# A change to a kernel

A Trainium2 kernel in raw Bass. Each change is traced through the code before it is run; then its result is given, and at the end why.

## The inputs

The reference program's inputs, by name, type and shape:

~~~text
x: float32 [64, 64, 256]
ctx_2048: float32 [64, 64, 256]
itok_BxS_0_1023: int32 [64, 64]
mask_BxS2_bk0: bool [64, 64]
L0_ffn_gate_w: float32 [32, 256]
L0_ffn_gate_bias: float32 [32]
L0_ffn_w1: float32 [32, 256, 128]
L0_ffn_w2: float32 [32, 128, 256]
L0_ffn_w3: float32 [32, 256, 128]
L0_ffn_shared_gate: float32 [256, 256]
L0_ffn_shared_up: float32 [256, 256]
L0_ffn_shared_down: float32 [256, 256]
L1_xattn_Wh: float32 [2, 128, 128]
L1_xattn_wg_w: float32 [256, 256]
L1_xattn_wo_w: float32 [256, 256]
L1_xattn_gn_gamma: float32 [256]
L1_xattn_gn_beta: float32 [256]
L1_ffn_in_gamma: float32 [256]
L1_ffn_in_beta: float32 [256]
L1_ffn_agg_w: float32 [256, 256]
L1_ffn_agg_b: float32 [256]
L1_ffn_pn_gamma: float32 [256]
L1_ffn_pn_beta: float32 [256]
L1_ffn_d1_w: float32 [256, 1024]
L1_ffn_d1_b: float32 [1024]
L1_ffn_d2_w: float32 [1024, 256]
L1_ffn_d2_b: float32 [256]
L1_ffn_bc_w: float32 [256, 256]
L1_ffn_bc_b: float32 [256]
L1_ffn_gate_w: float32 [256, 256]
L1_ffn_gate_b: float32 [256]
L1_ffn_out_gamma: float32 [256]
L1_ffn_out_beta: float32 [256]
L2_xattn_W_kvc: float32 [256, 64]
L2_xattn_W_dq: float32 [256, 96]
L2_xattn_W_uq: float32 [96, 2048]
L2_xattn_W_qr: float32 [96, 1024]
L2_xattn_W_uk: float32 [64, 2048]
L2_xattn_W_kr: float32 [64, 64]
L2_xattn_W_uv: float32 [64, 2048]
L2_xattn_W_o: float32 [2048, 256]
L2_ffn_w1: float32 [704, 256]
L2_ffn_w2: float32 [704, 256]
L2_ffn_w3: float32 [256, 704]
L3_xattn_gamma: float32 []
L3_ffn_gate_w: float32 [8, 256]
L3_ffn_w1: float32 [8, 256, 176]
L3_ffn_w2: float32 [8, 176, 256]
L3_ffn_w3: float32 [8, 256, 176]
L3_ffn_sw1: float32 [256, 176]
L3_ffn_sw2: float32 [176, 256]
L3_ffn_sw3: float32 [256, 176]
~~~

## The kernel

This version passes the check below. Parts that the changes do not touch are left out, as marked.

~~~python
from contextlib import ExitStack
import numpy as np
import concourse.bass as bass
from concourse import mybir
ALU = mybir.AluOpType
ACT = mybir.ActivationFunctionType
AX = mybir.AxisListType
F32 = mybir.dt.float32
BF16 = mybir.dt.bfloat16
I32 = mybir.dt.int32
U32 = mybir.dt.uint32
U8 = mybir.dt.uint8
F32R = mybir.dt.float32r
P = 128
B, S, D = 64, 64, 256
N = B * S
NT = N // P
DK = D // P
# ... lines 19 to 30 left out
H3 = 8
DQ3 = S // H3
E3, HID3, TOP3, SCALE3 = 8, 176, 2, 2.5
HH3 = HID3 // 2
BUF3, ROWS3 = 4, 4 * DQ3
BASE3, TOP_ROW3 = (0, P // 2), P // 2 - 2
# ... lines 37 to 51 left out
def settle(eng, passed):
    eng.sem_inc(passed, 1)
# ... lines 54 to 60 left out
CONSTS = {}
# ... lines 62 to 69 left out
    def put(name, v, rows=slice(0, P)):
# ... lines 71 to 82 left out
    gam = (1.0 - 2.0 ** (-5.0 - np.arange(H1, dtype=np.float32))).astype(np.float32)
# ... lines 84 to 91 left out
    low = (np.arange(G0)[None, :] < np.arange(G0)[:, None]).astype(np.float32)
# ... lines 93 to 114 left out
def whole(ap):
    return ap.bitcast(F32)
def at_tile(ap, t):
    return ap[:, bass.ds(t, 1), :].rearrange("p a n -> p (a n)")
# ... lines 119 to 140 left out
def finish_stats(nc, c, ch, cols, shift=None):
# ... lines 142 to 150 left out
        last = nc.tensor.transpose(bank[:, k * P:(k + 1) * P], src[:, k * P:(k + 1) * P], c.ident)
# ... lines 152 to 154 left out
        self.space, self.at = space, 0
    def take(self, rows, a, b):
        part = self.space[0:rows, self.at:self.at + a * b]
        self.at += a * b
        return part.rearrange("p (a b) -> p a b", a=a)
def stage_l0_attention(nc, c):
    with ExitStack() as ctx:
        sb = lambda n, sh, dt=F32: ctx.enter_context(nc.sbuf_tensor(n, sh, dt))
        CTX, LEAD, KR, R, CH = 10, 3, 6, 3, 4
        PER = NT // CH
# ... lines 165 to 173 left out
        k_parts = sb("k_parts_a", [P, KR, 2, D], F32R)
# ... lines 175 to 412 left out
def stage_l0_ffn(nc, c):
    with ExitStack() as ctx:
        sb = lambda n, sh, dt=F32: ctx.enter_context(nc.sbuf_tensor(n, sh, dt))
        NE, LATE, R, GROUP, HALF = NT * E0, NT // 2, 3, 4, NT // 2 * E0
# ... lines 417 to 433 left out
        high = sb("high", [P, NE], BF16); low = sb("low", [P, NE], BF16)
# ... lines 435 to 617 left out
                v.tensor_tensor(c.x[:, t, :], down(t), c.x[:, t, :], ALU.add).then_inc(s["x_done"], 1)
# ... lines 619 to 753 left out
        sb = lambda n, sh, dt=F32: ctx.enter_context(nc.sbuf_tensor(n, sh, dt))
# ... lines 755 to 765 left out
        turned = lambda g: c.bank[2 + g % 2][:, 0:P]
# ... lines 767 to 782 left out
            def gather(g):
                wait(pool, "feat_ready", g + 1 - XG)
                wait(pool, "hid_ready", g + 1 - XG)
                nc.gpsimd.indirect_dma_start(
                    out=xg[:, g % XG, :], out_offset=None, in_=c.xn_rows[:, :],
                    in_offset=bass.IndirectOffsetOnAxis(ap=idx[:, g:g + 1], axis=0),
                ).then_inc(s[gathered[g % XG]], 16)
# ... lines 790 to 855 left out
            def copy(g):
                act.wait_ge(s["turned_ready"], g + 1)
                wait(act, "down_ready", g - 1)
                act.copy(hT[:, g % 2, :], turned(g)).then_inc(s["hT_ready"], 1)
# ... lines 860 to 881 left out
            def finish(g):
                dve.wait_ge(s["down_ready"], g + 1)
                for a in range(2):
                    wait(dve, f"added{a}", 16 * (g + 1 - Y))
                v.tensor_copy(y[:, g % Y, :], out(g)).then_inc(s["y_ready"], 1)
# ... lines 887 to 891 left out
def stage_l1_scores(nc, c):
    with ExitStack() as ctx:
        sb = lambda n, sh, dt=F32: ctx.enter_context(nc.sbuf_tensor(n, sh, dt))
# ... lines 895 to 898 left out
        MR = 2
# ... lines 900 to 909 left out
        PIECES = [(0, 1), (1, 2), (2, WIDE)] + [(WIDE * g, WIDE * g + WIDE) for g in range(1, GR)]
# ... lines 911 to 914 left out
        slot = lambda u: PIECES[u][0] // WIDE % MR
# ... lines 916 to 1013 left out
        def _(dve):
# ... lines 1015 to 1027 left out
            def quantize(n):
                src = raw12[:, n, :] if n < 2 else raw3[:, :, :].rearrange("p a b -> p (a b)")
                dst = c.w12[:, n, :] if n < 2 else c.w3[:, :, :].rearrange("p a b -> p (a b)")
                low = below[:, 0:DK * HID2 if n < 2 else FT2 * D]
# ... lines 1032 to 1076 left out
def stage_l1_mix(nc, c):
    with ExitStack() as ctx:
        sb = lambda n, sh, dt=F32: ctx.enter_context(nc.sbuf_tensor(n, sh, dt))
        PAIRS, RING = NT // 2, 3
# ... lines 1081 to 1088 left out
        cols = lambda p: slice(2 * p, 2 * p + 2)
        mixed = lambda p: c.bank[p % 3]
        turned = lambda p: c.bank[3 + p % 2]
# ... lines 1092 to 1172 left out
        def _(dve):
            ch, sch = Chain(dve, s["mix_chain"]), Chain(dve, s["stat_chain"])
            v = nc.vector
            def stats(p):
                dve.wait_ge(s["mixed_ready"], p + 1)
                for a, t in enumerate(pair(p)):
                    last = v.bn_stats(bn[:, t, :], mixed(p)[:, a * D:(a + 1) * D])
                ch.link(last)
                for t in pair(p):
                    last = v.bn_aggr(mv[:, t, :], bn[:, t, :])
                ch.link(last)
                v.tensor_scalar(ve[:, cols(p)], mv[:, cols(p), 1], GN_EPS, None, ALU.add).then_inc(s["var_ready"], 1)
# ... lines 1185 to 1188 left out
            def add(p):
                dve.wait_ge(s["out_ready"], p + 1)
                both = c.x[:, cols(p), :].rearrange("p t n -> p (t n)")
                v.tensor_tensor(both, out(p)[:, :], both, ALU.add).then_inc(s["x_done"], 1)
# ... lines 1193 to 1206 left out
def stage_l1_think(nc, c):
    with ExitStack() as ctx:
        sb = lambda n, sh, dt=F32: ctx.enter_context(nc.sbuf_tensor(n, sh, dt))
        M = B
# ... lines 1211 to 1237 left out
        group = lambda g: range(WIDE * g, WIDE * g + WIDE)
        feat = lambda t: c.bank[4 + t % 2][:, 0:D]
        lin = lambda t: c.bank[6 + t % 2][:, 0:D]
        SUMS = (6, 7, 0, 1)
        both = lambda p: c.bank[SUMS[p % 4]][:, :]
# ... lines 1243 to 1247 left out
        def _(sp):
            rows = lambda name: sp.dma_start(row[name][:, :], c.d["f1_" + name].broadcast_to([M, D]))
# ... lines 1250 to 1278 left out
            for g in range(GR):
                wait(sp, "gated_ready", WIDE * (g + 1 - TH))
                for b in range(2):
                    rows = c.think_rows[NT * b + WIDE * g:NT * b + WIDE * g + WIDE, :].unsqueeze(0)
# ... lines 1283 to 1287 left out
        def _(pool):
# ... lines 1289 to 1297 left out
            def rstd(g):
                pool.wait_ge(s["var_ready"], g + 1)
                cols = slice(WIDE * g, WIDE * g + WIDE)
# ... lines 1301 to 1446 left out
        def _(dve):
# ... lines 1448 to 1516 left out
            def front(g):
# ... lines 1518 to 1524 left out
                cols = slice(WIDE * g, WIDE * g + WIDE)
                v.tensor_scalar(ve_g[:, cols], mv_g[:, cols, 1], EPS1, None, ALU.add).then_inc(s["var_ready"], 1)
            def middle(g):
                cols = slice(WIDE * g, WIDE * g + WIDE)
# ... lines 1529 to 1555 left out
def stage_l2_attention(nc, c):
    with ExitStack() as ctx:
        sb = lambda n, sh, dt=F32: ctx.enter_context(nc.sbuf_tensor(n, sh, dt))
# ... lines 1559 to 1575 left out
        def heads(n):
# ... lines 1577 to 1701 left out
        def _(act):
# ... lines 1703 to 1724 left out
            def turned(t, j, n):
# ... lines 1726 to 1775 left out
        def _(dve):
# ... lines 1777 to 1794 left out
                v.tensor_reduce(mx[:, j, heads(n)], sc[:, j, heads(n), :], AX.X, ALU.max).then_inc(s["max_ready"], 1)
            def sums(t, j, n):
# ... lines 1797 to 1799 left out
                v.reciprocal(sm[:, j, heads(n)], sm[:, j, heads(n)]).then_inc(s["sum_ready"], 1)
            def back(t, j):
                dve.wait_ge(s["out_ready"], ready(t))
                v.tensor_tensor(at_tile(c.x, t), bank(j, 2)[:, 0:D], at_tile(c.x, t), ALU.add).then_inc(s["x_done"], 1)
            def stats(t):
                dve.wait_ge(s["x_done"], ready(t))
                v.bn_stats(at_tile(c.bn, t), at_tile(c.x, t))
# ... lines 1807 to 1821 left out
            dve.sem_inc(s["stats_done"], 1)
# ... lines 1823 to 1835 left out
def stage_l2_ternary(nc, c):
    with ExitStack() as ctx:
        sb = lambda n, sh, dt=F32: ctx.enter_context(nc.sbuf_tensor(n, sh, dt))
# ... lines 1839 to 1843 left out
        s = open_sems(nc, ctx, "stat_chain p_xq p_high p_low p_keys p_values p_ones p_stored0 p_stored1 p_loaded m_loaded pad_set wgate_ready wup_ready w3_ready xn_ready feat_ready xhigh_ready "
# ... lines 1845 to 1852 left out
        def turned(j, f):
# ... lines 1854 to 1866 left out
        PARTS = 6
        p_stored = ("p_stored0", "p_stored1")
        def part_of(t, lag):
            n, at = divmod(t - PARTS - lag, 4)
# ... lines 1871 to 1903 stand in the diff
                        "turned_ready down_ready x_done")
            give_credit(pool, s, "hhigh_ready hlow_ready", 2)
            def before():
                nc.gpsimd.tensor_copy(w12[:, 1, :], c.w12[:, 1, :]).then_inc(s["wup_ready"], 1)
                for a in (hhigh, hlow):
                    nc.gpsimd.memset(whole(a[:, :, 5 * P:HW]), 0.0).then_inc(s["pad_set"], 1)
                pool.wait_ge(s["pad_set"], 2)
                pool.wait_ge(s["wup_ready"], 1)
            def x3_low(n):
# ... lines 1913 to 1915 left out
                    pool.wait_ge(s[p_stored[n % 2]], 32 * (n // 2))
                nc.gpsimd.tensor_tensor(parts[:, 1, :], c.xq3[:, n % 2, :], whole(parts[:, 0, :]),
                                        ALU.subtract).then_inc(s["p_low"], 1)
            def fixed_rows(t):
# ... lines 1920 to 1926 stand in the diff
                if t < 2 * BUF3:
                    fixed_rows(t)
                elif t < 2 * BUF3 + 4:
# ... lines 1930 to 1940 stand in the diff
            run(pool, before, step, lambda t, j: None, lambda t, j: None)
        @block.tensor
        def _(pe):
            def features(t, j):
# ... lines 1945 to 1947 left out
            def upward(t, j):
                pe.wait_ge(s["xlow_ready"], ready(t))
                pe.wait_ge(s["x_done"], freed(t))
                chunks = up_chunks(j)
                for n, done in enumerate(("gate_ready", "up_ready")):
                    if t == 0:
                        pe.wait_ge(s[("wgate_ready", "wup_ready")[n]], 1)
                    for k in range(DK):
                        cols = slice(k * P, (k + 1) * P)
                        for part, lhsT in enumerate((xhigh[:, j, cols], xlow[:, j, cols])):
                            for _, hidden, dst in chunks[2 * n:2 * n + 2]:
                                last = nc.tensor.matmul(dst, lhsT, w12[:, n, HID2 * k + hidden.start:HID2 * k + hidden.stop],
                                                        start=(k == 0 and part == 0), stop=(k == DK - 1 and part == 1),
                                                        skip_group_check=True)
# ... lines 1962 to 1967 left out
            def downward(t, j):
                if t == 0:
                    pe.wait_ge(s["w3_ready"], 1)
                for f in range(FT2):
                    if f in (0, 4):
                        pe.wait_ge(s["hlow_ready"], halves(t, f // 4))
                    cols = slice(f * P, (f + 1) * P)
# ... lines 1975 to 1996 left out
        def _(act):
            def feat_copy(t, j):
                act.wait_ge(s["feat_ready"], ready(t))
                act.wait_ge(s["up_ready"], freed(t))
                act.copy(xhigh[:, j, :], feat(j)[:, 0:D]).then_inc(s["xhigh_ready"], 1)
# ... lines 2002 to 2020 left out
            def high(n):
# ... lines 2022 to 2037 left out
        def _(dve):
# ... lines 2039 to 2042 left out
            def x_low(t, j):
                dve.wait_ge(s["xhigh_ready"], ready(t))
                dve.wait_ge(s["up_ready"], freed(t))
                v.tensor_tensor(xlow[:, j, :], feat(j)[:, 0:D], whole(xhigh[:, j, :]), ALU.subtract).then_inc(s["xlow_ready"], 1)
# ... lines 2047 to 2093 left out
            def step_before_last(t, j):
                hidden_low(t, j)
                hidden(t + 1, 1 - j)
                scaled_stats(slice(BUF3, NT - 4))
                add(t, j)
            def last_step(t, j):
# ... lines 2100 to 2137 stand in the diff
            return t * QU + i + 1 + 2 * QU
        def tile_ready(t):
            return t + 1 + BUF
        def wait(eng, sem, count):
            if not (isinstance(count, int) and count <= 0):
                eng.wait_ge(s[sem], count)
# ... lines 2144 to 2150 stand in the diff
            def to(self, ahead):
                return At(self.g + (self.n + ahead) // BUF, (self.n + ahead) % BUF)
            @property
            def t(self):
                return self.g * BUF + self.n
            def exists(self, ahead=0):
                return not isinstance(self.g, int) or 0 <= self.g * BUF + self.n + ahead < NT
# ... lines 2158 to 2165 left out
        def slot(i, r):
            return 4 * (i % 2) + r
        @block.sync
        def _(sp):
            def store(a):
                wait(sp, "low_ready", a.t + 1)
                settle(sp, s["sp_passed"])
                for n in range(2):
                    sp.dma_start(c.q_parts[n, :, bass.ds(a.t * 2 * H3, 2 * H3), :].rearrange("c h l -> h c l"),
                                 whole(parts[:, a.n % 2, n, :])).then_inc(s[stored[a.n % 2]], 16)
# ... lines 2176 to 2189 stand in the diff
                sp.dma_start(vt[:, a.n, :, :], c.d["ctx_cols"][bass.ds(a.t, 1)].rearrange(
                    "a p k n -> p (a k) n")).then_inc(s[vt_loaded[a.n]], 16)
# ... lines 2192 to 2224 stand in the diff
                pool.sem_inc(s[name], 16)
            for name in tile_sems.split():
                pool.sem_inc(s[name], BUF)
            pool.sem_inc(s["used_ready"], 2 * QU)
            for name in ("xq_ready", "high_ready", "low_ready"):
                pool.sem_inc(s[name], AHEAD)
# ... lines 2231 to 2237 stand in the diff
                pool.wait_ge(s[vt_loaded[a.n]], 16 * (a.g + 1))
                settle(pool, s["pool_passed"])
# ... lines 2240 to 2246 stand in the diff
                pool.wait_ge(s["max_turned"], tile_ready(a.t) - BUF)
                settle(pool, s["pool_passed"])
                nc.gpsimd.tensor_copy(mx_high[:, :, :], mx[:, a.n, :, 0, :]).then_inc(s["max_high"], 1)
                pool.wait_ge(s["max_high"], tile_ready(a.t))
                nc.gpsimd.tensor_tensor(mx[:, a.n, :, 1, :], mx[:, a.n, :, 0, :], whole(mx_high[:, :, :]),
                                        ALU.subtract).then_inc(s["max_split"], 1)
            def x_low(a):
                b = a.n % 2
                wait(pool, "high_ready", a.t + 1)
                if a.exists(-2):
                    pool.wait_ge(s[stored[b]], 32 * uses(a))
                settle(pool, s["pool_passed"])
# ... lines 2259 to 2293 stand in the diff
                        last = nc.tensor.matmul(scores(r)[:, qt * D:(qt + 1) * D],
                                                q[base:base + TOP_ROW3, b, at + qt * P:at + qt * P + P],
# ... lines 2296 to 2304 stand in the diff
                nc.tensor.transpose(max_rows, mx[:, a.n, :, :, :].rearrange("p g a n -> p (g a n)"),
                                    c.ident).then_inc(s["max_turned"], 1)
            def turned_pair(a, i, p):
                if i == 0 and p == 0:
                    pe.wait_ge(s[rows_loaded[a.n]], 32 * a.g + 32)
                pe.wait_ge(s["exp_ready"], max(unit_ready(a.t, i, r) - turned_after[r] for r in (2 * p, 2 * p + 1)))
                for lt in range(DK):
                    for r in (2 * p, 2 * p + 1):
                        base, b, at = place(a.n, i, r)
                        used = slice(base, base + TOP_ROW3 + 2)
                        last = nc.tensor.matmul(scoresT(r)[:, lt * D:(lt + 1) * D], k[used, b, at + lt * P:at + lt * P + P],
                                                q[used, b, at:at + D], start=True, stop=True)
                        if lt == DK - 1:
                            last.then_inc(s["turned_ready"], 1)
            def read(a, i, lt):
                if lt == 0:
                    pe.wait_ge(s["exp_ready"], unit_ready(a.t, i, 3))
# ... lines 2322 to 2343 stand in the diff
                            read(a.to(-1), QU - 1, p)
# ... lines 2345 to 2351 stand in the diff
                                        c.ident).then_inc(s["max_turned"], 1)
            run(pe, tile)
            for p in range(2):
                read(At(NT // BUF - 1, BUF - 1), QU - 1, p)
        @block.scalar
        def _(act):
            def rows_copy(a):
                act.wait_ge(s["max_turned"], tile_ready(a.t))
                if a.exists(-BUF):
                    act.wait_ge(s[rows_loaded[a.n]], 32 * a.g)
                act.copy(rows[:, a.n, :], max_rows).then_inc(s["rows_ready"], 1)
            def high(a):
                b = a.n % 2
                wait(act, "xq_ready", a.t + 1)
                if a.exists(-2):
                    act.wait_ge(s[stored[b]], 32 * uses(a))
# ... lines 2368 to 2378 stand in the diff
                nc.scalar.activation(e[:, slot(i, r), :, :].rearrange("p k n -> p (k n)"), scoresT(r)[:, :],
                                     ACT.Exp).then_inc(s["exp_ready"], 1)
            def tile(a):
                for i in range(QU):
                    if i == 2 and a.exists(1):
# ... lines 2384 to 2392 stand in the diff
            out_copy(At(NT // BUF - 1, BUF - 1))
        @block.vector
        def _(dve):
            v = nc.vector
            def maxima(a, i, r):
                if i == 0 and r == 0:
# ... lines 2399 to 2411 stand in the diff
            def stats(a):
                dve.wait_ge(s["x_done"], tile_ready(a.t))
                v.bn_stats(at_tile(c.bn, a.t), at_tile(c.x, a.t))
            def tile(a):
                for i in range(QU):
# ... lines 2417 to 2427 stand in the diff
                for i in range(QU):
                    for r in range(4):
                        maxima(At(0, n), i, r)
            finish_stats(nc, c, sch, LATE4)
            sch.link(v.tensor_scalar(c.rstd[:, LATE4], c.rstd[:, LATE4], float(np.float32(DQ3) ** np.float32(-0.5)), None,
# ... lines 2433 to 2443 stand in the diff
        GR, PER, RING = NT // WIDE, 3, 5
        FRONT, FIRST = GR * PER, NT - 4
        UNITS = NT + T3
        GOT, SUMS, SPARE = 8, 6, E3 - 1
# ... lines 2448 to 2458 left out
        base = sb("base_3", [P, E3]); area = sb("area_3", [P, E3]); which = sb("which_3", [P, E3]); many = sb("many_3", [P, 1])
# ... lines 2460 to 2477 left out
        turned = lambda u: c.bank[2 + (u % 2 if u > FIRST else 0)][0:HH3, 0:2 * P]
# ... lines 2479 to 2484 left out
        slot = lambda t: t % (RING * WIDE)
# ... lines 2486 to 2496 left out
        def _(sp):
# ... lines 2498 to 2509 left out
            sp.dma_start(empty[:, :, 0:D], pads[:, 0:1, 0:D].broadcast_to([P, SPARE, D])).then_inc(s["spare_out"], 16)
# ... lines 2511 to 2513 left out
            for e in range(E3):
                at = nc.values_load(base_i[0:1, e:e + 1], engines=(mybir.EngineType.SP,), min_val=0, max_val=E3 * AREA3 - P)
# ... lines 2516 to 2520 left out
            for n in range(T3):
                at = nc.values_load(at_row_i[0:1, n:n + 1], engines=(mybir.EngineType.SP,), min_val=0,
# ... lines 2523 to 2572 left out
        def _(pe):
# ... lines 2574 to 2605 left out
            def hidden(u):
                wait(pe, "hid_ready", u - 1)
                if not routed(u):
                    pe.wait_ge(s["feat_copied"], tile(u) + 1)
                    src, w = lambda k: xT3[:, tile(u), k * P:(k + 1) * P], lambda k: c.w13s[:, k, :]
                else:
                    n = u - FIRST
                    pe.wait_ge(s["xT_ready"], n + 1)
                    src = lambda k: xT[:, n % 3, k * P:(k + 1) * P]
# ... lines 2615 to 2674 left out
        def _(act):
# ... lines 2676 to 2687 left out
            def copy(u):
                act.wait_ge(s["turned_ready"], u + 1)
                wait(act, "down_ready", u - 1)
                act.copy(hT[:, u % 2, :], turned(u)).then_inc(s["hT_ready"], 1)
# ... lines 2692 to 2718 left out
        def _(dve):
# ... lines 2720 to 2764 left out
            def tables():
# ... lines 2766 to 2771 left out
                at, step = 0, 1
                while step < E3:
                    v.tensor_copy(ends[:, 1 - at, 0:step], ends[:, at, 0:step])
                    ch.link(v.tensor_tensor(ends[:, 1 - at, step:E3], ends[:, at, step:E3], ends[:, at, 0:E3 - step], ALU.add))
                    at, step = 1 - at, 2 * step
# ... lines 2777 to 2811 left out
            def finish(u):
                dve.wait_ge(s["down_ready"], u + 1)
                if not routed(u):
                    v.tensor_tensor(c.x[:, tile(u), :], out(u), c.x[:, tile(u), :], ALU.add).then_inc(s["out_done"], 1)
                else:
                    n = u - FIRST
                    v.tensor_copy(y[:, n % GOT, :], out(u)).then_inc(s["out_done"], 1)
# ... lines 2819 to 2865 left out
def layers(nc, c):
    with ExitStack() as tern:
        c.w12 = tern.enter_context(nc.sbuf_tensor("w12", [P, 2, DK * HID2], BF16))
        c.w3 = tern.enter_context(nc.sbuf_tensor("w3q", [P, FT2, D], BF16))
        first_layers(nc, c)
        late = lambda n, sh, dt=F32: tern.enter_context(nc.sbuf_tensor(n, sh, dt))
# ... lines 2872 to 2880 stand in the diff
            stage_l3_attention(nc, c)
        stage_l3_moe(nc, c)
def first_layers(nc, c):
    with ExitStack() as keys:
# ... lines 2885 to 2920 left out
def build_program(nc, d):
# ... lines 2922 to 2925 left out
    with ExitStack() as ctx:
        sb = lambda n, sh, dt=F32: ctx.enter_context(nc.sbuf_tensor(n, sh, dt))
        c.bank = [ctx.enter_context(nc.psum_tensor(f"bank{k}", [P, 512], F32)) for k in range(8)]
        c.x = sb("x_all", [P, NT, D])
        c.bn = sb("bn_all", [P, NT, 6])
# ... lines 2931 to 2935 left out
        part = lambda n: c.const[:, CONSTS[n][0]:CONSTS[n][1]]
        c.ident, c.cos, c.sin, c.before, c.iota = (part(n) for n in ("ident", "cos", "sin", "before", "iota"))
        c.moe = [nc.dram_tensor(f"moe_rows{a}", (NX, D), F32, kind="Internal").ap() for a in range(2)]
        c.think_rows = nc.dram_tensor("think_rows", (B, D), F32, kind="Internal").ap()
        c.rows3 = nc.dram_tensor("rows3", (E3 * AREA3 + (E3 - 1) * P, ROW3), F32, kind="Internal").ap()
        c.y3 = nc.dram_tensor("y3", (TOP3 * N + (2 * E3 - 1) * P, D), F32, kind="Internal").ap()
# ... lines 2942 to 2947 stand in the diff
        c.diag, c.blank, c.row_no = part("diag"), part("blank"), part("row")
        layers(nc, c)
def lay_out(inputs):
    f = {k: np.asarray(v) for k, v in inputs.items()}
# ... lines 2952 to 2978 left out
    a.update({
        "wdq": f["L2_xattn_W_dq"],
        "wuqT": f["L2_xattn_W_uq"].reshape(QC, H2, HD2).transpose(2, 1, 0),
        "wukT": f["L2_xattn_W_uk"].reshape(KVC, H2, HD2).transpose(2, 1, 0),
        "wuvT": f["L2_xattn_W_uv"].reshape(KVC, H2, HD2).transpose(2, 1, 0),
# ... lines 2984 to 2990 stand in the diff
    })
    return {k: np.ascontiguousarray(v) for k, v in a.items()}
def kernel(**inputs):
    import concourse.bacc as bacc
# ... lines 2995 to 3003 left out
~~~

## The check

Each version is built for the chip and then run in the instruction-level simulator with its race detector on. The run must end, and the outputs must be finite and agree with the reference within bounds. A version can fail by a data race, a semaphore race, a deadlock, NaN or inf, wrong values, a read of memory that it has not written, or a refusal by the build. The simulator fills memory that was never written with NaN and refuses most reads of bytes that still belong to an earlier tile.

## Change 1, to the kernel above

~~~diff
--- before.py
+++ after.py
@@ -1871,33 +1871,33 @@
             return n if at == 0 and 0 <= n < BUF3 else None
         @block.sync
         def _(sp):
-            sp.dma_start(c.gam3[:, :], c.d["gamma3"][:, :]).then_inc(s["m_loaded"], 16)
+            sp.dma_start(c.gam3[:, :], c.d["gamma3"].broadcast_to([P, 1])).then_inc(s["m_loaded"], 16)
             sp.dma_start(c.wg3[:, :, :], c.d["g3w"].rearrange("(k p) n -> p k n", p=P)).then_inc(s["m_loaded"], 16)
             for n, name in enumerate(("s3w1", "s3w3")):
                 sp.dma_start(c.w13s[:, :, n * HID3:(n + 1) * HID3],
                              c.d[name].rearrange("(k p) n -> p k n", p=P)).then_inc(s["m_loaded"], 16)
             sp.dma_start(c.w2s[:, :, :], c.d["s3w2"].rearrange("(k p) n -> p k n", p=HH3)).then_inc(s["m_loaded"], 16)
             for n in range(BUF3):
-                both = slice(2 * n, 2 * n + 2)
-                for g, base in enumerate(BASE3):
-                    k_rows = head_rows(c.k_parts, n, g)
-                    for m in range(2):
-                        rows = slice(base + 2 * DQ3 * m, base + 2 * DQ3 * (m + 1))
-                        sp.dma_start(whole(c.k3[rows, both, :]), k_rows).then_inc(s["p_loaded"], 16)
+                for b, base in enumerate(BASE3):
+                    k_rows = batch_rows(c.k_parts, n, b).unsqueeze(0)
+                    sp.dma_start(whole(c.k3[base:base + ROWS3, n, :]),
+                                 k_rows.broadcast_to([2, 2 * DQ3, H3 * D])).then_inc(s["p_loaded"], 16)
                 sp.dma_start(c.vt3[:, n, :, :], c.d["ctx_cols"][n]).then_inc(s["p_loaded"], 16)
             for n in range(BUF3):
-                both, cols = slice(2 * n, 2 * n + 2), slice(2 * n * H3, 2 * n * H3 + 2 * H3)
+                cols = slice(2 * n * H3, 2 * n * H3 + 2 * H3)
                 sp.wait_ge(s["p_low"], n + 1)
                 for m in range(2):
                     sp.dma_start(c.q_parts[m, :, cols, :].rearrange("c h l -> h c l"),
                                  whole(c.parts3[:, n % 2, m, :])).then_inc(s[p_stored[n % 2]], 16)
                 sp.wait_ge(s[p_stored[n % 2]], 32 * (n // 2) + 32)
-                for g, base in enumerate(BASE3):
-                    for b in range(2):
-                        sp.dma_start(whole(c.q3[base:base + ROWS3, 2 * n + b, :]),
-                                     copied_rows(c.q_parts, n, g, b)).then_inc(s["p_loaded"], 16)
+                for b, base in enumerate(BASE3):
+                    q_rows = batch_rows(c.q_parts, n, b).unsqueeze(1)
+                    sp.dma_start(whole(c.q3[base:base + ROWS3, n, :]),
+                                 q_rows.broadcast_to([2 * DQ3, 2, H3 * D])).then_inc(s["p_loaded"], 16)
+            sp.wait_ge(s["p_ones"], 5)
+            sp.dma_start(c.rec_rows.rearrange("n a r l -> (n a r) l"), c.rec3[0:64, 0, 0, :]).then_inc(s["p_loaded"], 16)
             sp.wait_ge(s["m_loaded"], 80)
-            sp.wait_ge(s["p_loaded"], 144 * BUF3)
+            sp.wait_ge(s["p_loaded"], 80 * BUF3 + 16)
         @block.gpsimd
         def _(pool):
             give_credit(pool, s, "xn_ready feat_ready xhigh_ready xlow_ready gate_ready up_ready sig_ready h_ready "
@@ -1920,7 +1920,8 @@
                 for n, (a, value) in enumerate(((c.k3, 1.0), (c.q3, 0.0))):
                     for m, base in enumerate(BASE3):
                         at = slice(base + ROWS3, base + 2 * ROWS3)
-                        nc.gpsimd.memset(whole(a[at, t, :]), value).then_inc(s["p_keys"], 1)
+                        nc.gpsimd.memset(whole(a[at, t // 2, t % 2 * (H3 // 2 * D):(t % 2 + 1) * (H3 // 2 * D)]),
+                                         value).then_inc(s["p_keys"], 1)
                         pool.wait_ge(s["p_keys"], 4 * t + 2 * n + m + 1)
             def step(t, j):
                 pool.wait_ge(s["xlow_ready"], ready(t))
@@ -1930,11 +1931,12 @@
                     r = t - 2 * BUF3
                     nc.gpsimd.memset(c.val3[:, :, r, :, :, :], 0.0).then_inc(s["p_values"], 1)
                 elif t == 2 * BUF3 + 4:
+                    nc.gpsimd.memset(c.rec3[:, :, :, :], 0.0).then_inc(s["p_ones"], 1)
+                    pool.wait_ge(s["p_ones"], 1)
                     pool.wait_ge(s["p_values"], 4)
-                    for n in range(2):
-                        for i in range(4):
-                            sums = 8 * ((i + 2) % 4)
-                            nc.gpsimd.memset(c.val3[:, n, :, i, :, sums:sums + 8], 1.0).then_inc(s["p_ones"], 1)
+                    for i in range(4):
+                        sums = DQ3 * (i ^ 1)
+                        nc.gpsimd.memset(c.val3[:, :, :, i, :, sums:sums + 1], 1.0).then_inc(s["p_ones"], 1)
                 n = part_of(t, 1)
                 if n is not None:
                     x3_low(n)
@@ -2100,38 +2102,37 @@
                 hidden_low(t, j)
                 add(t, j)
             run(dve, before, step, step_before_last, last_step)
-def head_rows(ap, both, g):
-    return ap[:, :, 2 * H3 * both:2 * H3 * both + 2 * H3, :].rearrange("a c (b g h) l -> g (a c) b (h l)", b=2, g=2)[g]
-def copied_rows(ap, both, g, b):
-    return head_rows(ap, both, g)[:, b, :].unsqueeze(1).broadcast_to([2 * DQ3, 2, H3 // 2 * D])
+def batch_rows(ap, t, b):
+    heads = (2 * t + b) * H3
+    return ap[:, :, bass.ds(heads, H3), :].rearrange("a c h l -> (a c) (h l)")
 def stage_l3_attention(nc, c):
     with ExitStack() as ctx:
         sb = lambda n, sh, dt=F32: ctx.enter_context(nc.sbuf_tensor(n, sh, dt))
         R = ROWS3
         BUF, LEAD, QU = BUF3, 2, 4
         NP1, NE, AHEAD = 4, 8, 4
-        q, k, vt, val, gam = c.q3, c.k3, c.vt3, c.val3, c.gam3
+        q, k, vt, val, gam, rec = c.q3, c.k3, c.vt3, c.val3, c.gam3, c.rec3
         xq, parts = c.xq3, c.parts3
         mx = sb("mx_3", [P, BUF, 2, 2, 2 * H3]); mx_high = sb("mx_high_3", [P, 2, 2 * H3], F32R)
         rows = sb("rows_3", [8 * H3, BUF, P], F32R)
         e = sb("e_3", [P, NE, DK, D])
-        nd = sb("nd_3", [P, 2, 2, D]); merged = sb("merged_3", [P, 2, 2, D]); rec = sb("rec_3", [P, D]); on = sb("on_3", [P, D])
+        nd = sb("nd_3", [P, BUF, 2, D]); den = sb("den_3", [P, 2, 32]); inv = sb("inv_3", [P, 2, 32]); on = sb("on_3", [P, 2, D])
+        den_loaded, rec_stored, rec_loaded = ([f"{name}{n}" for n in range(2)] for name in ("den_loaded", "rec_stored", "rec_loaded"))
         vt_loaded = [f"vt_loaded{n}" for n in range(BUF)]
         stored = [f"q_stored{n}" for n in range(2)]
         qk_loaded = [f"qk_loaded{n}" for n in range(BUF)]
         rows_loaded = [f"rows_loaded{n}" for n in range(BUF)]
-        all_merged = [f"all_merged{n}" for n in range(2)]
         unit_sems = "scores_ready max_ready turned_ready exp_ready"
-        tile_sems = "max_high max_split max_turned rows_ready val_ready out_copied rec_ready on_ready x_done"
+        tile_sems = "max_high max_split max_turned rows_ready val_ready out_copied inv_ready on_ready on_added x_done"
         s = open_sems(nc, ctx, "stat_chain pe_passed pool_passed sp_passed act_passed dve_passed used_ready "
                       "xq_ready high_ready low_ready "
-                      + unit_sems + " " + tile_sems + " " + " ".join(qk_loaded + rows_loaded + vt_loaded + stored + all_merged))
+                      + unit_sems + " " + tile_sems + " " + " ".join(qk_loaded + rows_loaded + vt_loaded + stored + den_loaded + rec_stored + rec_loaded))
         block = ctx.enter_context(nc.Block())
         scores = lambda r: c.bank[r % NP1]
         turned_bank, turned_after = (4, 5, 7, 4), (1, 4, 4, 3)
         scoresT = lambda r: c.bank[turned_bank[r]]
         readout = c.bank[6]
-        max_rows = c.bank[3][0:8 * H3, 0:P]
+        max_rows = c.bank[7][0:8 * H3, 0:P]
         def unit_ready(t, i, r):
             return t * 16 + 4 * i + r + 1 + 16
         def quad_ready(t, i):
@@ -2144,7 +2145,9 @@
         def uses(a):
             return 2 * a.g + a.n // 2
         def place(t, i, r):
-            return BASE3[r % 2], 2 * (t % BUF) + r // 2, i * D
+            return BASE3[r % 2], t % BUF, (QU * (r // 2) + i) * D
+        def group(r):
+            return 2 * (r % 2) + r // 2
         class At:
             def __init__(self, g, n):
                 self.g, self.n = g, n
@@ -2176,14 +2179,12 @@
             def load(a):
                 sp.wait_ge(s[stored[a.n % 2]], 32 * (uses(a) + 1))
                 settle(sp, s["sp_passed"])
-                both = slice(2 * a.n, 2 * a.n + 2)
-                for g, base in enumerate(BASE3):
-                    for b in range(2):
-                        sp.dma_start(whole(q[base:base + R, 2 * a.n + b, :]),
-                                     copied_rows(c.q_parts, a.t, g, b)).then_inc(s[qk_loaded[a.n]], 16)
-                    for m in range(2):
-                        sp.dma_start(whole(k[base + 2 * DQ3 * m:base + 2 * DQ3 * (m + 1), both, :]),
-                                     head_rows(c.k_parts, a.t, g)).then_inc(s[qk_loaded[a.n]], 16)
+                for b, base in enumerate(BASE3):
+                    q_rows, k_rows = batch_rows(c.q_parts, a.t, b).unsqueeze(1), batch_rows(c.k_parts, a.t, b).unsqueeze(0)
+                    sp.dma_start(whole(q[base:base + R, a.n, :]),
+                                 q_rows.broadcast_to([2 * DQ3, 2, H3 * D])).then_inc(s[qk_loaded[a.n]], 16)
+                    sp.dma_start(whole(k[base:base + R, a.n, :]),
+                                 k_rows.broadcast_to([2, 2 * DQ3, H3 * D])).then_inc(s[qk_loaded[a.n]], 16)
                 if a.exists(-BUF):
                     sp.wait_ge(s["val_ready"], tile_ready(a.t) - BUF)
                     settle(sp, s["sp_passed"])
@@ -2192,33 +2193,56 @@
             def lay_rows(a):
                 sp.wait_ge(s["rows_ready"], tile_ready(a.t))
                 settle(sp, s["sp_passed"])
-                for g, base in enumerate(BASE3):
+                for b, base in enumerate(BASE3):
                     at = slice(base + TOP_ROW3, base + TOP_ROW3 + 2)
-                    sp.dma_start(whole(q[at, 2 * a.n:2 * a.n + 2, :]),
-                                 whole(rows[4 * H3 * g:4 * H3 * g + 4 * H3, a.n, :])).then_inc(s[rows_loaded[a.n]], 16)
-            def merge(a):
+                    sp.dma_start(whole(q[at, a.n, :]),
+                                 whole(rows[4 * H3 * b:4 * H3 * b + 4 * H3, a.n, :])).then_inc(s[rows_loaded[a.n]], 16)
+            def gather(a):
                 b = a.n % 2
                 sp.wait_ge(s["out_copied"], tile_ready(a.t))
-                sp.wait_ge(s["x_done"], tile_ready(a.t) - 2)
+                sp.wait_ge(s["inv_ready"], tile_ready(a.t) - 2)
                 settle(sp, s["sp_passed"])
-                for r in range(4):
-                    low, high = slice(32 * r, 32 * r + 16), slice(32 * r + 16, 32 * r + 32)
-                    for dst, part, src, half_at in ((low, 0, low, 0), (high, 0, high, 1), (low, 1, high, 0), (high, 1, low, 1)):
-                        sp.dma_start(merged[dst, b, part, :], nd[src, b, half_at, :]).then_inc(s[all_merged[b]], 16)
+                for h in range(2):
+                    sp.dma_start(den[64 * h:64 * h + 64, b, :], nd[DQ3 * (1 - h)::2 * DQ3, a.n, h, :]).then_inc(s[den_loaded[b]], 16)
+            def store_inverse(a):
+                b = a.n % 2
+                sp.wait_ge(s["inv_ready"], tile_ready(a.t))
+                if a.exists(-2):
+                    sp.wait_ge(s[rec_loaded[b]], 32 * uses(a))
+                settle(sp, s["sp_passed"])
+                for h in range(2):
+                    sp.dma_start(c.rec_rows[b, h, h::2, :], inv[64 * h:64 * h + 64, b, :]).then_inc(s[rec_stored[b]], 16)
+            def load_inverse(a):
+                b = a.n % 2
+                sp.wait_ge(s[rec_stored[b]], 32 * (uses(a) + 1))
+                sp.wait_ge(s["on_ready"], tile_ready(a.t) - 2)
+                settle(sp, s["sp_passed"])
+                for h in range(2):
+                    sp.dma_start(rec[:, b, h, :], c.rec_rows[b, h, :, :].unsqueeze(1).broadcast_to(
+                        [2 * H3, DQ3, D])).then_inc(s[rec_loaded[b]], 16)
             def tile(a):
-                if a.exists(-1):
-                    merge(a.to(-1))
+                if a.exists(-2):
+                    store_inverse(a.to(-2))
                 if a.exists(1):
                     lay_rows(a.to(1))
                 if a.exists(AHEAD):
                     store(a.to(AHEAD))
+                if a.exists(-2):
+                    load_inverse(a.to(-2))
+                if a.exists(-1):
+                    gather(a.to(-1))
                 if a.exists(BUF):
                     sp.wait_ge(s["turned_ready"], unit_ready(a.t, 3, 3))
                     settle(sp, s["sp_passed"])
                     load(a.to(BUF))
             lay_rows(At(0, 0))
             run(sp, tile)
-            merge(At(NT // BUF - 1, BUF - 1))
+            end = At(NT // BUF - 1, BUF - 1)
+            store_inverse(end.to(-1))
+            gather(end)
+            load_inverse(end.to(-1))
+            store_inverse(end)
+            load_inverse(end)
         @block.gpsimd
         def _(pool):
             for name in unit_sems.split():
@@ -2231,7 +2255,7 @@
             for n in range(2):
                 pool.sem_inc(s[stored[n]], 32 * (AHEAD // 2))
             for n in range(BUF):
-                pool.sem_inc(s[qk_loaded[n]], 128)
+                pool.sem_inc(s[qk_loaded[n]], 64)
                 pool.sem_inc(s[vt_loaded[n]], 16)
             def values(a):
                 pool.wait_ge(s["used_ready"], quad_ready(a.t - 2, 3))
@@ -2240,7 +2264,8 @@
                 for lt in range(DK):
                     place = val[:, a.n % 2, :, :, lt, 0:DQ3]
                     diagonal = bass.AP(place.tensor, place.offset, [place.ap[0], [256, QU], [64 + DQ3, QU], [1, DQ3]])
-                    last = nc.gpsimd.tensor_copy(diagonal, vt[:, a.n, lt, :].rearrange("p (r i c) -> p r i c", r=QU, i=QU))
+                    last = nc.gpsimd.tensor_scalar(diagonal, vt[:, a.n, lt, :].rearrange("p (r i c) -> p r i c", r=QU, i=QU),
+                                                   gam[:, 0:1], None, ALU.mult)
                 last.then_inc(s["val_ready"], 1)
             def split_max(a):
                 pool.wait_ge(s["max_ready"], unit_ready(a.t, 3, 3))
@@ -2259,35 +2284,37 @@
                 nc.gpsimd.tensor_tensor(parts[:, b, 1, :], xq[:, b, :], whole(parts[:, b, 0, :]),
                                         ALU.subtract).then_inc(s["low_ready"], 1)
             def finish(a):
-                pool.wait_ge(s["rec_ready"], tile_ready(a.t))
+                b = a.n % 2
+                pool.wait_ge(s[rec_loaded[b]], 32 * (uses(a) + 1))
                 pool.wait_ge(s["x_done"], tile_ready(a.t) - 1)
                 settle(pool, s["pool_passed"])
-                nc.gpsimd.tensor_tensor(on[:, :], merged[:, a.n % 2, 0, :], rec[:, :], ALU.mult).then_inc(s["on_ready"], 1)
+                nc.gpsimd.tensor_tensor(on[:, :, :], nd[:, a.n, :, :], rec[:, b, :, :], ALU.mult).then_inc(s["on_ready"], 1)
                 pool.wait_ge(s["on_ready"], tile_ready(a.t))
-                nc.gpsimd.tensor_tensor(at_tile(c.x, a.t), at_tile(c.x, a.t), on[:, :], ALU.add).then_inc(s["x_done"], 1)
+                nc.gpsimd.tensor_tensor(on[:, 0, :], on[:, 0, :], on[:, 1, :], ALU.add).then_inc(s["on_added"], 1)
+                pool.wait_ge(s["on_added"], tile_ready(a.t))
+                nc.gpsimd.tensor_tensor(at_tile(c.x, a.t), at_tile(c.x, a.t), on[:, 0, :], ALU.add).then_inc(s["x_done"], 1)
             def tile(a):
                 for i in range(QU):
                     for r in range(4):
                         if (i, r) == (0, 1) and a.exists(1):
                             split_max(a.to(1))
+                        if (i, r) == (0, 2) and a.exists(-3):
+                            finish(a.to(-3))
                         if (i, r) == (1, 3) and a.exists(1):
                             values(a.to(1))
-                        if (i, r) == (3, 0) and a.exists(AHEAD):
+                        if (i, r) == (2, 0) and a.exists(AHEAD):
                             x_low(a.to(AHEAD))
-                        if (i, r) == (3, 3) and a.exists(-1):
-                            finish(a.to(-1))
             values(At(0, 0))
             split_max(At(0, 0))
             run(pool, tile)
-            finish(At(NT // BUF - 1, BUF - 1))
+            for n in (3, 2, 1):
+                finish(At(NT // BUF - 1, BUF - n))
         @block.tensor
         def _(pe):
-            def score_pair(a, i, p, turned=None):
+            def score_pair(a, i, p):
                 if i == 0 and p == 0:
-                    pe.wait_ge(s[qk_loaded[a.n]], 128 * a.g + 128)
+                    pe.wait_ge(s[qk_loaded[a.n]], 64 * a.g + 64)
                 pe.wait_ge(s["max_ready"], unit_ready(a.t, i, 2 * p + 1) - NP1)
-                if turned is not None:
-                    pe.wait_ge(s["rows_ready"], tile_ready(turned.t))
                 for qt in range(2):
                     for r in (2 * p, 2 * p + 1):
                         base, b, at = place(a.n, i, r)
@@ -2296,9 +2323,8 @@
                                                 k[base:base + TOP_ROW3, b, at:at + D], start=True, stop=True)
                         if qt == 1:
                             last.then_inc(s["scores_ready"], 1)
-            def turn_max(a):
-                if a.exists(1):
-                    pe.wait_ge(s["max_ready"], unit_ready(a.t + 1, 1, 3))
+            def turn_max(a, freed_at):
+                pe.wait_ge(s["exp_ready"], freed_at)
                 pe.wait_ge(s["max_split"], tile_ready(a.t))
                 pe.wait_ge(s["rows_ready"], tile_ready(a.t) - 1)
                 settle(pe, s["pe_passed"])
@@ -2322,22 +2348,25 @@
                     if i == 0:
                         pe.wait_ge(s["val_ready"], tile_ready(a.t))
                         pe.wait_ge(s["out_copied"], tile_ready(a.t) - 1)
-                side = slice(i // 2 * D, i // 2 * D + D)
+                side = slice(i % 2 * D, i % 2 * D + D)
                 for r in range(4):
-                    last = nc.tensor.matmul(readout[32 * r:32 * r + 32, side], val[:, a.n % 2, r, i, lt, :],
-                                            e[:, slot(i, r), lt, :], start=(i % 2 == 0 and lt == 0),
-                                            stop=(i % 2 == 1 and lt == DK - 1), skip_group_check=True)
+                    g = group(r)
+                    last = nc.tensor.matmul(readout[32 * g:32 * g + 32, side], val[:, a.n % 2, g, i, lt, :],
+                                            e[:, slot(i, r), lt, :], start=(i == 0 and lt == 0),
+                                            stop=(i >= 2 and lt == DK - 1), skip_group_check=True)
                 if lt == DK - 1:
                     last.then_inc(s["used_ready"], 1)
             def tile(a):
                 for i in range(QU):
                     turning = i == 2 and a.exists(1)
                     if turning:
-                        turn_max(a.to(1))
+                        turn_max(a.to(1), unit_ready(a.t, 1, 2))
                     for p in range(2):
+                        if turning and p == 1:
+                            pe.wait_ge(s["rows_ready"], tile_ready(a.t + 1))
                         turned_pair(a, i, p)
                         if a.exists(LEAD):
-                            score_pair(a.to(LEAD), i, p, a.to(1) if turning and p == 1 else None)
+                            score_pair(a.to(LEAD), i, p)
                         if i > 0:
                             read(a, i - 1, p)
                         elif a.exists(-1):
@@ -2345,7 +2374,7 @@
             for n in range(LEAD):
                 for i in range(QU):
                     for p in range(2):
-                        score_pair(At(0, n), i, p, At(0, 0) if (n, i, p) == (1, 0, 1) else None)
+                        score_pair(At(0, n), i, p)
                 if n == 0:
                     pe.wait_ge(s["max_split"], tile_ready(0))
                     nc.tensor.transpose(max_rows, mx[:, 0, :, :, :].rearrange("p g a n -> p (g a n)"),
@@ -2368,11 +2397,8 @@
                 act.copy(parts[:, b, 0, :], xq[:, b, :]).then_inc(s["high_ready"], 1)
             def out_copy(a):
                 act.wait_ge(s["used_ready"], quad_ready(a.t, 3))
-                if a.exists(-2):
-                    act.wait_ge(s[all_merged[a.n % 2]], 256 * uses(a))
-                for half_at in range(2):
-                    last = act.mul(nd[:, a.n % 2, half_at, :], readout[:, half_at * D:half_at * D + D], gam[:, half_at:half_at + 1])
-                last.then_inc(s["out_copied"], 1)
+                act.wait_ge(s["on_ready"], tile_ready(a.t) - BUF)
+                act.copy(nd[:, a.n, :, :].rearrange("p h n -> p (h n)"), readout[:, :]).then_inc(s["out_copied"], 1)
             def exponent(a, i, r):
                 act.wait_ge(s["turned_ready"], unit_ready(a.t, i, r))
                 act.wait_ge(s["used_ready"], quad_ready(a.t, i) - 2)
@@ -2384,9 +2410,9 @@
                         rows_copy(a.to(1))
                     for r in range(4):
                         exponent(a, i, r)
-                        if (i, r) == (1, 0) and a.exists(-1):
+                        if (i, r) == (0, 3) and a.exists(-1):
                             out_copy(a.to(-1))
-                        if (i, r) == (2, 3) and a.exists(AHEAD):
+                        if (i, r) == (1, 2) and a.exists(AHEAD):
                             high(a.to(AHEAD))
             rows_copy(At(0, 0))
             run(act, tile)
@@ -2399,13 +2425,15 @@
                     dve.wait_ge(s["max_turned"], tile_ready(a.t) - BUF)
                     dve.wait_ge(s["max_split"], tile_ready(a.t) - BUF)
                 dve.wait_ge(s["scores_ready"], unit_ready(a.t, i, r))
-                at = H3 * (r // 2) + 2 * i
+                at = 2 * (QU * (r // 2) + i)
                 v.tensor_reduce(mx[:, a.n, r % 2, 0, at:at + 2], scores(r)[:, :].rearrange("p (a n) -> p a n", a=2), AX.X,
                                 ALU.max, negate=True).then_inc(s["max_ready"], 1)
             def invert(a):
-                dve.wait_ge(s[all_merged[a.n % 2]], 256 * (uses(a) + 1))
-                dve.wait_ge(s["on_ready"], tile_ready(a.t) - 1)
-                v.reciprocal(rec[:, :], merged[:, a.n % 2, 1, :]).then_inc(s["rec_ready"], 1)
+                b = a.n % 2
+                dve.wait_ge(s[den_loaded[b]], 32 * (uses(a) + 1))
+                if a.exists(-2):
+                    dve.wait_ge(s[rec_stored[b]], 32 * uses(a))
+                v.reciprocal(inv[:, b, :], den[:, b, :]).then_inc(s["inv_ready"], 1)
             def norm(a):
                 wait(dve, "low_ready", a.t - 1)
                 normalize(nc, c, xq[:, a.n % 2, :], a.t).then_inc(s["xq_ready"], 1)
@@ -2417,11 +2445,11 @@
                     for r in range(4):
                         if a.exists(LEAD):
                             maxima(a.to(LEAD), i, r)
-                        if (i, r) == (3, 1) and a.exists(-1):
-                            invert(a.to(-1))
-                        if (i, r) == (0, 2) and a.exists(-2):
-                            stats(a.to(-2))
-                        if (i, r) == (1, 2) and a.exists(AHEAD):
+                        if (i, r) == (1, 1) and a.exists(-2):
+                            invert(a.to(-2))
+                        if (i, r) == (1, 3) and a.exists(-3):
+                            stats(a.to(-3))
+                        if (i, r) == (0, 2) and a.exists(AHEAD):
                             norm(a.to(AHEAD))
             sch = Chain(dve, s["stat_chain"])
             for n in range(LEAD):
@@ -2433,11 +2461,11 @@
                                      ALU.mult))
             run(dve, tile)
             end = At(NT // BUF - 1, BUF - 1)
-            dve.wait_ge(s["rec_ready"], tile_ready(end.t) - 1)
             finish_stats(nc, c, sch, EARLY)
-            invert(end)
-            stats(end.to(-1))
-            stats(end)
+            for n in (2, 1):
+                invert(At(NT // BUF - 1, BUF - n))
+            for n in (3, 2, 1):
+                stats(At(NT // BUF - 1, BUF - n))
 def stage_l3_moe(nc, c):
     with ExitStack() as ctx:
         sb = lambda n, sh, dt=F32: ctx.enter_context(nc.sbuf_tensor(n, sh, dt))
@@ -2872,9 +2900,9 @@
         c.wg3 = late("wg_3", [P, DK, E3]); c.w13s = late("w13_shared", [P, DK, 2 * HID3]); c.w2s = late("w2_shared", [HH3, 2, D])
         with ExitStack() as att:
             l3 = lambda n, sh, dt=F32: att.enter_context(nc.sbuf_tensor(n, sh, dt))
-            c.q3 = l3("q_3", [P, 2 * BUF3, H3 // 2 * D], F32R); c.k3 = l3("k_3", [P, 2 * BUF3, H3 // 2 * D], F32R)
-            c.vt3 = l3("vt_3", [P, BUF3, DK, P]); c.gam3 = l3("gam_3", [P, 2])
-            c.val3 = l3("val_3", [P, 2, 4, 4, DK, 32])
+            c.q3 = l3("q_3", [P, BUF3, H3 * D], F32R); c.k3 = l3("k_3", [P, BUF3, H3 * D], F32R)
+            c.vt3 = l3("vt_3", [P, BUF3, DK, P]); c.gam3 = l3("gam_3", [P, 1])
+            c.val3 = l3("val_3", [P, 2, 4, 4, DK, 32]); c.rec3 = l3("rec_3", [P, 2, 2, D])
             c.xq3 = l3("xq_3", [P, 2, D]); c.parts3 = l3("parts_3", [P, 2, 2, D], F32R)
             stage_l2_ternary(nc, c)
             recycle(nc)
@@ -2942,6 +2970,7 @@
         c.xn_rows = nc.dram_tensor("xn_rows", (NX, D + E0), F32, kind="Internal").ap()
         c.slot_ids = nc.dram_tensor("slot_ids", (2, P, 8), I32, kind="Internal").ap()
         c.q_parts = nc.dram_tensor("q_parts", (2, DQ3, B * H3, D), F32, kind="Internal").ap()
+        c.rec_rows = nc.dram_tensor("rec_rows", (2, 2, 2 * H3, D), F32, kind="Internal").ap()
         c.k_parts = nc.dram_tensor("k_parts", (DQ3, 2, B * H3, D), F32, kind="Internal").ap()
         c.decay, c.lower = part("decay"), part("lower")
         c.cos_one = part("one")
@@ -2984,7 +3013,7 @@
         "wqr": f["L2_xattn_W_qr"].reshape(QC, H2, R2),
         "wo2": f["L2_xattn_W_o"].reshape(H2, HD2, D).transpose(1, 0, 2),
         "t1": f["L2_ffn_w1"].T, "t2": f["L2_ffn_w2"].T, "t3": f["L2_ffn_w3"].T,
-        "gamma3": np.where((np.arange(P)[:, None] // 16 % 2) == np.arange(2)[None, :], f["L3_xattn_gamma"].reshape(1, 1), np.float32(1.0)).astype(np.float32),
+        "gamma3": f["L3_xattn_gamma"].reshape(1, 1),
         "g3w": f["L3_ffn_gate_w"].T,
         "e3w1": f["L3_ffn_w1"], "e3w2": f["L3_ffn_w2"], "e3w3": f["L3_ffn_w3"],
         "s3w1": f["L3_ffn_sw1"], "s3w2": f["L3_ffn_sw2"], "s3w3": f["L3_ffn_sw3"],
~~~

### Trace

1. The hunks in order.
- Ternary sync block: `gam3` becomes a broadcast scalar, `q3`/`k3` load per batch, `rec_rows` is cleared, and counts become `p_ones` 5 and `p_loaded` `80 * BUF3 + 16`.
- Pool: the padding memsets are re-sliced, `rec3` is zeroed, and the ones columns become one wide at `DQ3 * (i ^ 1)`.
- Helpers and buffers: `batch_rows`; `nd` with 4 slots; `den`, `inv`, `on`; semaphore triples; `max_rows` in bank 7.
- `place` and `group`.
- Sync: `load`, `lay_rows`, `gather`, `store_inverse`, `load_inverse`.
- Pool: `values` scales by gamma, and `finish` runs three tiles late.
- PE: `turn_max` waits, readout sides and starts.
- Act: `out_copy`, placements.
- DVE: `maxima` index, `invert`, `stats`, epilogue.
- Shapes of `q3`, `k3`, `gam3`, `rec3`; new DRAM `rec_rows`; `gamma3`.

2. Operand rows. A q partition is 2*(8m+d)+dup = 16m+2d+dup. A k partition is 16m+2d+part, since `unsqueeze(0)` repeats the sixteen rows. All four part products appear in 32 rows. Padding: t=0..7 covers slots 0..3, both 1024-column halves. The maxima land at `2 * (QU * (r // 2) + i)`, which is head*2+qt; `lay_rows` moves 32x128 = 4096 elements into 2x2048, in head order. These agree.

3. Counts in the ternary block. Each n issues 2 k, 1 vt and 2 q DMAs, 80 in all, and 4 of them plus the clearing DMA give 336. `p_ones` gets 1 from `rec3` and 4 from ones memsets, so 5 is reachable. The clearing DMA reads `rec3[0:64,0,0,:]`, zeroed before `p_ones` reached 1. Closed.

4. Do sums and values overlap in the readout? Head i writes rows 8i on side i%2, and its sum goes to row 8*(i^1) on the same side. Side 0 has values at 0 and 16 and sums at 8 and 24; side 1 has the reverse. The start is only at i=0, lt=0. By the Trainium skill's PSUM page, that clears the bits of the whole bank over the quadrant, so i=1 overwrites side 1 and i=2 and i=3 accumulate. `group(r)` gives four distinct quadrants, g = 2*batch + head//4, matching `vt` order (r i c).

5. Reciprocals. `nd[8*(1-h)::16]` selects 8 rows of 256, filling 64x32 of `den`. For h=0, row 8+16j holds head 2j, and `rec_rows[b, 0, 0::2]` receives it; h=1 gives head 2j+1 likewise. The other parity stays zero, so `on` discards the sums. No zero denominator arises, because the maximum is subtracted.

6. Bank 7. `turn_max(a+1)` at i=2 waits for `exp_ready` of (t,1,2), the last reader there. The next writer, r=2 at i=2, follows `rows_ready` of t+1. Act issues `rows_copy` before exponent (2,0), so no cycle. Closed.

7. Buffer reuse. `gather(t)` waits `inv_ready` for t-2. `invert(t)` waits `rec_stored` at 32*uses. `store_inverse(t)` waits `rec_loaded` at 32*uses. `load_inverse(t)` waits `on_ready` for t-2. `out_copy(t)` waits `on_ready` for t-4, which follows `gather(t-4)` through the reciprocal chain. At t=0 the credit of 4 exceeds `tile_ready(0)-2` = 3. The uses are 0 for t=0 and 1, then 1 for t=2 and 3. Each pair of DMAs is drained before the next pair on its semaphore.

8. Deadlock? SP in tile t stops first at `store_inverse(t-2)`, needing DVE's `invert(t-2)` at (1,1). That needs `gather(t-2)`, issued in SP tile t-1 after `out_copied` t-2, which Act makes at (0,3) of tile t-1. DVE's earlier maxima need scores of t+2, whose operands were loaded in SP tile t-2. The epilogue order `store_inverse(30)`, `gather(31)`, `load_inverse(30)`, `store_inverse(31)` matches `invert` 30, 31. No cycle.

9. Space: `nd` +4 KiB, `merged` -4, `rec` +3, `on` +1, `den` and `inv` +0.5. The total cannot be formed from the printed lines.

10. The DVE epilogue. The removed line is `dve.wait_ge(s["rec_ready"], tile_ready(end.t) - 1)`, standing before `finish_stats(nc, c, sch, EARLY)`. It waited for `invert(30)`, which came after `stats(29)` on the queue. So it made the preceding `bn_stats` writes complete before the aggregation read `c.bn`. What takes its place? In tile 30, (1,1) is `invert(28)` and (1,3) is `stats(27)`. In tile 31, (1,1) is `invert(29)` and (1,3) is `stats(28)`. No maxima or norm exist there. Then `finish_stats` follows directly.

11. Does another wait cover `stats(28)`? `stats(28)` has no `then_inc`, and DVE issues no wait after it in the printed lines before `finish_stats`. Does one cover `stats(27)`? After it DVE waits for `den_loaded` of 29, `rec_stored` of 27 and `x_done` of 28. The first follows `inv_ready` of 27, the second `invert(27)`, the third `invert(28)`; all of these were issued before `stats(27)`. So none proves that `stats(27)` finished. The Trainium skill's VectorE page says a same-engine read after write is not made safe by the pipeline flush, and that AWS's compiler treats it as needing a semaphore. The code itself links `bn_stats` to `bn_aggr` in `stage_l1_mix`.

12. The bounds of `EARLY` and the head of `finish_stats` are left out. If `EARLY` reaches tile 27 or 28, the read of `c.bn` is unordered. If it reached 29, the statistic would also be stale, as `stats(29)` now comes after. If it stopped well before, or if `finish_stats` waited first, this would close.

13. Weighing: layouts, counts and rings close. The open point is the lost wait before aggregation, a same-engine data race on `c.bn` on every schedule if `EARLY` ends at NT-4 or later. Stale values for tile 29 rank below. The forecast is a data race, with doubt resting on the unseen bounds.

Verdict before the run: it fails with a data race (chance of passing: 40 in 100).

### Result

The version failed with a data race.

~~~text
RaceCondition: Single-core race (core 0)
READ(bn_all) without proper synchronization with prior op WRITE(bn_all) which is DVE instruction #3047, but this READ is only synchronized with DVE instructions through #3046.
Prior Instruction I-22424 : DVE BNStats wait:S[x_done_9]>=32 out=[dt.float32@bn_all_set+162:[[192, 128], [1, 6]]] in=[dt.float32@x_all_set+6912:[[8192, 128], [1, 256]]] 
Current Instruction I-22430 : DVE TensorTensor out=[dt.float32@mean_all_set:[[32, 128], [1, 28]]] in=[dt.float32@bn_all_set+1:[[192, 128], [6, 28]], dt.float32@bn_all_set+4:[[192, 128], [6, 28]]] op=AluOpType.add 
Prior Instruction Traceback:
  File 
~~~

## Trying a fix

Steps 10 to 12 found it: write 162 = 27 * 6 is `stats(27)`, DVE #3047, and the read spans tiles 0 to 27, with `invert(28)` likely the covered #3046. A wait for `invert(29)`, queued after `stats(27)`, must precede `finish_stats`; the traceback is cut.

~~~diff
--- before.py
+++ after.py
@@ -2462,4 +2462,5 @@
             run(dve, tile)
             end = At(NT // BUF - 1, BUF - 1)
+            dve.wait_ge(s["inv_ready"], tile_ready(end.t) - 2)
             finish_stats(nc, c, sch, EARLY)
             for n in (2, 1):
~~~

The count is 36 - 2 = 34: the credit of 4 and the inverts of tiles 0 to 29. `invert(29)` stands in tile 31, behind `stats(27)`, so its completion covers every write that the aggregation reads. It does not depend on the epilogue, so no cycle arises, and the increments of tiles 30 and 31 follow the wait. No space is added. A fault later in the run, hidden by this one, is the remaining risk. Chance of passing: 88 in 100.

The patched version passed the check.

The run confirms that waiting for `invert(29)` before the aggregation clears the race, and that no second fault which the check finds was hidden behind it; the patched version was not run on a chip. The patch cures the fault and keeps all of the change. It gives up only the freedom to start `finish_stats` before `invert(29)` has completed; `stats(28)` may still be in flight. The wait for `invert(29)` is one way and not the only one: a signal on the `bn_stats` of `stats(27)`, with a wait for it before `finish_stats`, would prove the same write.

## Why change 1 failed

The deciding rule is the check's demand for proven completion: queue order alone does not order a read after a write of the same engine, and a `bn_stats` without a signal of its own is proven finished by a wait that cannot pass before the completion increment of a DVE instruction issued after it. The Trainium skill's VectorE page also says that the pipeline flush does not make such a read safe.

In the first kernel the deleted wait, at 35, proved `invert(30)`, which followed `stats(29)`.

That page measured staleness gone with one intervening DVE op. Here `invert(29)` and `stats(28)` intervene, so a chip is likely unharmed (not run).

The trace in hindsight. The forecast was right. Steps 10 and 11 decided it, and they hold. Step 12 rested on the left-out bounds of `EARLY` and the left-out head of `finish_stats`; the message settles both, with 28 statistics read and no covering wait. The same count ends the second worry, the value for tile 29, since the early read stops at tile 27. Step 9 left the space total open; the failing version was built and simulated, so it fitted. Step 11 did not weigh the two DVE instructions between `stats(27)` and the read, which matter on a chip. The patched version passed with one added wait, so the layouts, counts and rings that steps 2 to 8 closed raised no fault in the check.

To carry over. When a change delays or deletes work in a pipelined DVE loop, find for every write that a later instruction of the same engine reads an explicit drain between the two, or a wait between them that cannot pass before that write is complete. The wait may be on the write's own increment, on the completion increment of a later instruction of that engine, or on another engine's increment that itself follows one of these. A `bn_stats` that the aggregation does not read, as `stats(28)` here, needs none for it.
